# Separate steady-state instruction orders for batches 2 and up on the tensor, scalar and vector engines in the pipelined attention-plus-experts kernel

A Trainium2 kernel in raw Bass, reviewed for correctness before it was run.

## The reference

~~~python
import numpy as np
import jax
import jax.numpy as jnp
def _softmax(x, axis=-1):
    return jax.nn.softmax(x, axis=axis)
def _gelu(x):
    return jax.nn.gelu(x, approximate=True)
def _silu(x):
    return jax.nn.silu(x)
def _sigmoid(x):
    return jax.nn.sigmoid(x)
def _layernorm(x, axis=-1, eps=1e-05):
    m = jnp.mean(x, axis=axis, keepdims=True)
    v = jnp.var(x, axis=axis, keepdims=True)
    return (x - m) / jnp.sqrt(v + eps)
def _scatter_add(tgt, idx, src, axis=0):
    return tgt.at[idx].add(src)
def _segment_sum(src, seg, n):
    return jax.ops.segment_sum(src, seg, n)
kernel_name = 'mk_seq_preln_d1_jaxref_r8_f59ed2'
def setup_inputs(seed: int=0):
    np.random.seed(seed)
    _w = jnp.asarray
    def _L0_attn_setup():
        import jax, jax.numpy as jnp
        import numpy as np
        NUM_HEADS = 16
        def _stablemax3_s(x):
            pos = 1.0 + x * (1.0 + 0.5 * x * (1.0 + x / 3.0))
            neg = 1.0 / (1.0 - x * (1.0 - 0.5 * x * (1.0 - x / 3.0)))
            return jnp.where(x >= 0, pos, neg)
        def stablemax3(logits, axis=-1):
            logits = logits - jnp.max(logits, axis=axis, keepdims=True)
            s = _stablemax3_s(logits)
            return s / jnp.sum(s, axis=axis, keepdims=True)
        key = jax.random.key(seed)
        k1, k2, k3 = jax.random.split(key, 3)
        B, S, D = (2, 256, 128)
        x = jax.random.normal(k1, (B, S, D), dtype=jnp.float32)
        w_qkv = jax.random.normal(k2, (3 * D, D), dtype=jnp.float32) * 0.02
        w_out = jax.random.normal(k3, (D, D), dtype=jnp.float32) * 0.02
        b_out = jnp.zeros((D,), dtype=jnp.float32)
        return {'x': x, 'w_qkv': w_qkv, 'w_out': w_out, 'b_out': b_out}
    _L0_attn_in = _L0_attn_setup()
    def _L0_ffn_setup():
        import jax, jax.numpy as jnp
        import numpy as np
        B, S, D, F, E, K = (4, 256, 128, 512, 4, 2)
        key = jax.random.key(seed)
        k = jax.random.split(key, 6)
        x = jax.random.normal(k[0], (B, S, D), jnp.float32)
        router_w = jax.random.normal(k[1], (D, E), jnp.float32) * D ** (-0.5)
        router_b = jnp.zeros((E,), jnp.float32)
        w1 = jax.random.normal(k[2], (E, D, F), jnp.float32) * 0.02
        w3 = jax.random.normal(k[3], (E, D, F), jnp.float32) * 0.02
        w2 = jax.random.normal(k[4], (E, F, D), jnp.float32) * 0.02
        return {'x': x, 'router_w': router_w, 'router_b': router_b, 'w1': w1, 'w3': w3, 'w2': w2}
    _L0_ffn_in = _L0_ffn_setup()
    _d = {'L0_attn_x': _L0_attn_in['x'], 'L0_attn_w_qkv': _L0_attn_in['w_qkv'], 'L0_attn_w_out': _L0_attn_in['w_out'], 'L0_attn_b_out': _L0_attn_in['b_out'], 'L0_ffn_router_w': _L0_ffn_in['router_w'], 'L0_ffn_router_b': _L0_ffn_in['router_b'], 'L0_ffn_w1': _L0_ffn_in['w1'], 'L0_ffn_w3': _L0_ffn_in['w3'], 'L0_ffn_w2': _L0_ffn_in['w2']}
    _x0 = _d['L0_attn_x']
    _d['L0_attn_x'] = jax.random.normal(jax.random.fold_in(jax.random.key(seed), 1), (32, 256, 128), dtype=_x0.dtype)
    del _x0
    return _d
def reference(L0_attn_x, L0_attn_w_qkv, L0_attn_w_out, L0_attn_b_out, L0_ffn_router_w, L0_ffn_router_b, L0_ffn_w1, L0_ffn_w3, L0_ffn_w2):
    def _L0_attn_ref(x, w_qkv, w_out, b_out):
        import jax, jax.numpy as jnp
        import numpy as np
        NUM_HEADS = 16
        def _stablemax3_s(x):
            pos = 1.0 + x * (1.0 + 0.5 * x * (1.0 + x / 3.0))
            neg = 1.0 / (1.0 - x * (1.0 - 0.5 * x * (1.0 - x / 3.0)))
            return jnp.where(x >= 0, pos, neg)
        def stablemax3(logits, axis=-1):
            logits = logits - jnp.max(logits, axis=axis, keepdims=True)
            s = _stablemax3_s(logits)
            return s / jnp.sum(s, axis=axis, keepdims=True)
        B, S, D = x.shape
        H = NUM_HEADS
        hd = D // H
        scale = hd ** (-0.5)
        qkv = x @ w_qkv.T
        qkv = qkv.reshape(B, S, 3, H, hd)
        qkv = jnp.transpose(qkv, (2, 0, 3, 1, 4))
        q, k, v = (qkv[0], qkv[1], qkv[2])
        attn = jnp.einsum('bhsd,bhtd->bhst', q, k) * scale
        attn = stablemax3(attn, axis=-1)
        out = jnp.einsum('bhst,bhtd->bhsd', attn, v)
        out = jnp.transpose(out, (0, 2, 1, 3)).reshape(B, S, D)
        return out @ w_out.T + b_out
    def _L0_ffn_ref(x, router_w, router_b, w1, w3, w2):
        import jax, jax.numpy as jnp
        import numpy as np
        B, S, D, F, E, K = (4, 256, 128, 512, 4, 2)
        b, s, d = x.shape
        T = b * s
        e = router_w.shape[1]
        xf = x.reshape(T, d)
        logits = xf @ router_w + router_b
        probs = jax.nn.softmax(logits, axis=-1)
        top_p, top_i = jax.lax.top_k(probs, K)
        top_p = top_p / jnp.sum(top_p, axis=-1, keepdims=True)
        gates = jnp.zeros((T, e), xf.dtype).at[jnp.arange(T)[:, None], top_i].add(top_p)
        h = jax.nn.silu(jnp.einsum('td,edf->etf', xf, w1)) * jnp.einsum('td,edf->etf', xf, w3)
        expert_out = jnp.einsum('etf,efd->etd', h, w2)
        out = jnp.einsum('te,etd->td', gates, expert_out)
        return out.reshape(b, s, d)
    x = L0_attn_x
    x = x + _L0_attn_ref(_layernorm(x, axis=-1), L0_attn_w_qkv, L0_attn_w_out, L0_attn_b_out)
    x = x + _L0_ffn_ref(_layernorm(x, axis=-1), L0_ffn_router_w, L0_ffn_router_b, L0_ffn_w1, L0_ffn_w3, L0_ffn_w2)
    return x
_drawn_inputs = setup_inputs
def setup_inputs(seed=0):
    import zlib
    import numpy as np
    out = dict(_drawn_inputs(seed))
    spreads = {'L0_attn_b_out': (0.0, 0.1), 'L0_ffn_router_b': (0.0, 0.8)}
    factors = {'L0_attn_w_qkv': 8.0,
     'L0_attn_w_out': 8.0,
     'L0_ffn_router_w': 8.0,
     'L0_ffn_w1': 6.373,
     'L0_ffn_w3': 6.343,
     'L0_ffn_w2': 6.352}
    for name, (base, spread) in spreads.items():
        noise = np.random.default_rng([zlib.crc32(name.encode()), seed]).standard_normal(out[name].shape)
        drawn = base * np.exp(spread * noise) if base else spread * noise
        out[name] = jnp.asarray(drawn.astype(out[name].dtype))
    for name, factor in factors.items():
        out[name] = (out[name] * factor).astype(out[name].dtype)
    return out
~~~

## The kernel before

This version passed the check below.

Parts that the change does not touch are left out, as marked.

~~~python
import concourse.bass as bass
from concourse import mybir
from contextlib import ExitStack
def attention_then_experts_kernel(nc: bass.Bass, x: bass.AP, w_qkv: bass.AP, w_out: bass.AP, b_out: bass.AP,
                                  router_w: bass.AP, router_b: bass.AP, w1: bass.AP, w3: bass.AP, w2: bass.AP,
                                  out: bass.AP):
    F32 = mybir.dt.float32
    F32R = mybir.dt.float32r
    ALU = mybir.AluOpType
    ACT = mybir.ActivationFunctionType
    AX = mybir.AxisListType
    B, S, D = x.shape
    E, _, F = w1.shape
    H = 16
    HD = D // H
    SCALE = float(HD) ** -0.5
    EPS = 1e-5
    C = S // 128
    G = H // 4
    FB = F // 128
    NB = E * FB
    U = G * C
    TILE = 32
    TERMS = 4
    HALF = 64
    MROW = 124
    STEP = HALF // HD
    GP = H // 2
    UP = NB // 2
    scratch = nc.dram_tensor("qk_scratch", [4, 128, S], F32).ap()
    gate_scratch = nc.dram_tensor("gate_scratch", [128, C * E], F32).ap()
# ... lines 32 to 34 left out
    with ctx:
        def sb(name, shape, dt=F32):
            return ctx.enter_context(nc.sbuf_tensor(name, shape, dt))
        def sem(name):
            return ctx.enter_context(nc.semaphore(name))
# ... lines 40 to 104 left out
        sc = ctx.enter_context(nc.psum_tensor("sc", [128, 2, 4 * S], F32))
        banks = ctx.enter_context(nc.psum_tensor("banks", [128, 3, 2 * S], F32))
# ... lines 107 to 110 left out
        misc = ctx.enter_context(nc.psum_tensor("misc", [128, 512], F32))
# ... lines 112 to 202 left out
        stored = [sem(f"stored{i}") for i in range(2)]
        TILED = 16 * 2 * TERMS
        STACKED = 16 * 12
        RANK = 2 + E.bit_length() - 1
        GATE = 4
        def no(i, off):
            return 2 * i + off
        def has(i, off):
            return not isinstance(i, int) or 0 <= no(i, off) < B
        def after(eng, s, count):
            if not isinstance(count, int) or count > 0:
                eng.wait_ge(s, count)
        def pair_count(i, off, each):
            return (i + off // 2 + 1) * each
        def over_batches(eng, half_a, half_b):
            for n in range(-2, 4):
                half_a(n // 2, n % 2)
                half_b(n // 2, n % 2)
            with eng.Fori(2, B // 2 - 2) as i:
                for off in range(2):
                    half_a(i, off)
                    half_b(i, off)
            for n in range(B - 4, B):
                half_a(n // 2, n % 2)
                half_b(n // 2, n % 2)
        LATE = B - 2
# ... lines 229 to 237 left out
        def blank_stacks(eng, par):
            if par == 0:
                eng.wait_ge(xn_ok, 1)
            eng.memset(q_stack[par][:].bitcast(F32), 0.0).then_inc(blank[par], 1)
            eng.memset(k_pad[par][:].bitcast(F32), 0.0).then_inc(blank[par], 1)
# ... lines 243 to 355 left out
        def _(pool):
# ... lines 357 to 472 left out
            def drain():
# ... lines 474 to 482 left out
                pool.wait_ge(newton_step, 4 * k + 3)
                nc.gpsimd.tensor_tensor(newton[:, s], newton[:, s], three_halves[:, s], ALU.add).then_inc(newton_step, 1)
                pool.wait_ge(newton_step, 4 * k + 4)
                nc.gpsimd.tensor_tensor(rstd[:, s], rstd0[:, s], newton[:, s], ALU.mult).then_inc(rstd_ok, 1)
# ... lines 487 to 491 left out
                nc.gpsimd.tensor_tensor(above[:].rearrange("p c i j -> p (c i j)"),
                                        above[:].rearrange("p c i j -> p (c i j)"),
                                        equal[:].rearrange("p c i j -> p (c i j)"), ALU.add).then_inc(rank_step, 1)
                j, step = E // 2, 2
                while j:
                    pool.wait_ge(rank_step, RANK * m + step)
                    dst = above[:, :, :, 0:j] if j > 1 else rank[:].unsqueeze(3)
                    nc.gpsimd.tensor_tensor(dst, above[:, :, :, 0:j], above[:, :, :, j:2 * j],
                                            ALU.add).then_inc(rank_step, 1)
                    j, step = j // 2, step + 1
            over_batches(pool, first_half, second_half)
            drain()
        @block.scalar
        def _(act):
            def first_half(i, off):
                n = no(i, off)
                if has(i, off - 2):
                    act.preload_act_table_set("silu_and_others")
                def square(u):
                    if not has(i, off):
                        return
# ... lines 513 to 515 left out
                    nc.scalar.activation(w_sq[:, u % 2, :], distance_buf(n, u),
                                         ACT.Square).then_inc(sq_ok, 1)
                def silu(u):
                    if not has(i, off - 2):
                        return
# ... lines 521 to 525 left out
                if isinstance(i, int) and n == -1:
                    act.wait_ge(qk_stored, 16)
                    for r, part in enumerate((0, 0, 2, 2)):
                        nc.scalar.dma_start(tile_rows(q_tile, r), tile_part(part)).then_inc(tiled, 16)
                    act.wait_ge(blank[0], 2)
                    for r, part in enumerate((0, 0, 2, 2)):
                        nc.scalar.dma_start(stack_rows(q_stack[0], r), stack_part(part)).then_inc(stacked[0], 16)
                def values_copied():
                    m, par = n + 1, (off + 1) % 2
                    if isinstance(i, int) and m < 2:
                        act.wait_ge(consts_v, 3 + 2 * par)
                    act.wait_ge(v_full, m + 1)
                    after(act, pv_full, G * (m - 1))
                    nc.scalar.copy(v_pad[par][:, :, :, 16:16 + HD],
                                   misc[:, 0:C * D].rearrange("p (c h d) -> p c h d", c=C, d=HD)).then_inc(v_ok, 1)
                early = isinstance(i, int) and n == 1
                square(0)
                square(1)
                if early:
                    square(2)
                    square(3)
                    square(4)
                if has(i, off + 1):
                    values_copied()
                if has(i, off - 1):
                    act.wait_ge(pv_full, G * n)
                    after(act, oq_full, n - 1)
                    nc.scalar.copy(o_T[:], pv).then_inc(o_ok, 1)
                silu(1)
                if not early:
                    square(2)
                silu(2)
                if not early:
                    square(3)
                silu(3)
                if not early:
                    square(4)
                silu(4)
                square(5)
                if early:
                    square(6)
                if has(i, off - 1):
                    m = n - 1
                    act.wait_ge(attnT_full, m + 1)
                    after(act, res_full, m)
                    nc.scalar.copy(attn_T[:], misc[:, 0:S]).then_inc(attnT_ok, 1)
                silu(5)
                if not early:
                    square(6)
                silu(6)
                square(7)
                silu(7)
            def second_half(i, off):
                n = no(i, off)
                if has(i, off - 2) or n == -2:
                    act.preload_act_table_set("natural_log_exp_and_others")
                def high_weights(k, hi):
                    nc.scalar.copy(hi[:].rearrange("p e f -> p (e f)"),
                                   hid[:, NB // 2 * k:NB // 2 * (k + 1), :].rearrange("p n t -> p (n t)")
                                   ).then_inc(w_hi_ok, 1)
                def log_of(g):
                    act.wait_ge(poly_ok, U * n + C * (g + 1))
                    nc.scalar.activation(poly[:, C * g:C * (g + 1), :], poly[:, C * g:C * (g + 1), :], ACT.Ln,
                                         bias=two[:]).then_inc(ln_ok, 1)
                def weights_of(g):
                    act.wait_ge(ln_ok, G * n + g + 1)
                    nc.scalar.activation(poly[:, C * g:C * (g + 1), :], poly[:, C * g:C * (g + 1), :], ACT.Exp,
                                         scale=-1.0).then_inc(p_ok, 1)
                if has(i, off):
                    log_of(0)
                lo, hi = (0 if has(i, off - 1) else C), (2 * C if has(i, off + 2) else C)
                if lo < hi:
                    k = n + 2
                    s = slice(lo, hi)
                    act.wait_ge(agg_ok, k + 1)
                    nc.scalar.activation(ln_var[:, s], mean_var[:, s, 1], ACT.Ln, bias=eps_all[:, 0:1]).then_inc(lnv_ok, 1)
                    act.wait_ge(lnv_ok, k + 1)
                    after(act, rstd_ok, k)
                    nc.scalar.activation(rstd0[:, s], ln_var[:, s], ACT.Exp, scale=-0.5).then_inc(rstd0_ok, 1)
                if isinstance(i, int) and n == -1:
                    act.wait_ge(stacked[0], STACKED)
                    nc.scalar.dma_start(hid[:, 0:NB // 2, :].rearrange("p (e k) t -> p e (k t)", e=E),
                                        w1.rearrange("e d f -> d e f")).then_inc(ld_w1, 16)
                    nc.scalar.dma_start(hid[:, NB // 2:NB, :].rearrange("p (e k) t -> p e (k t)", e=E),
                                        w3.rearrange("e d f -> d e f")).then_inc(ld_w3, 16)
                    act.wait_ge(xnT_full, 2)
                    nc.scalar.copy(xn_T[:], misc[:, S:2 * S]).then_inc(xnT_ok, 1)
                    act.wait_ge(ld_w1, 16)
                    high_weights(0, w1_hi)
                for g in range(G):
                    if has(i, off) and g < G - 1:
                        log_of(g + 1)
                    if has(i, off):
                        weights_of(g)
                if has(i, off - 1):
                    m = n - 1
                    act.wait_ge(shift_ok, m + 1)
                    after(act, gates_ok, GATE * m)
                    nc.scalar.activation(exp_l[:], shifted[:], ACT.Exp).then_inc(exp_ok, 1)
                if isinstance(i, int) and n == 0:
                    act.wait_ge(ld_w3, 16)
                    high_weights(1, w3_hi)
            def drain():
                def silu(m, u):
                    k = UP * m + u
                    act.wait_ge(a_full, k + 1)
# ... lines 632 to 634 left out
                act.preload_act_table_set("silu_and_others")
                act.wait_ge(pv_full, G * B)
                act.wait_ge(oq_full, B - 1)
                nc.scalar.copy(o_T[:], pv).then_inc(o_ok, 1)
                silu(LATE, 0)
                silu(LATE, 1)
                act.wait_ge(attnT_full, B)
                act.wait_ge(res_full, B - 1)
                nc.scalar.copy(attn_T[:], misc[:, 0:S]).then_inc(attnT_ok, 1)
                silu(LATE, 2)
                silu(LATE, 3)
# ... lines 646 to 657 left out
                act.wait_ge(shift_ok, m + 1)
                act.wait_ge(gates_ok, GATE * m)
                nc.scalar.activation(exp_l[:], shifted[:], ACT.Exp).then_inc(exp_ok, 1)
            act.wait_ge(consts_v, 1)
# ... lines 662 to 665 left out
        def _(dve):
# ... lines 667 to 669 left out
                by_part = misc[:].rearrange("p (s d) -> p s d", s=4)
                for part, factor in ((0, 1.0), (1, -SCALE), (2, 1.0), (3, 1.0)):
                    nc.vector.tensor_scalar(proj_T[:, part, :], by_part[:, part, :], factor, None,
                                            ALU.mult).then_inc(proj_ok, 1)
            def blank_values(par):
                nc.vector.memset(v_pad[par][:], 0.0).then_inc(consts_v, 1)
                dve.wait_ge(consts_v, 2 + 2 * par)
                nc.vector.memset(v_pad[par][:, :, :, 16 + HD], 1.0).then_inc(consts_v, 1)
            def input_statistics(m):
                dve.wait_ge(x_loaded, 16 * (m + 1))
                for c in range(C):
                    nc.vector.bn_stats(stats[:, C + c, :], x_in[:, c, :])
            def first_half(i, off):
                n = no(i, off)
                def hidden(u):
                    k = UP * (n - 2) + u
                    dve.wait_ge(b_full, k + 1)
                    dve.wait_ge(silu_ok, k + 1)
                    if u == 0:
                        after(dve, down_full, n - 2)
                    nc.vector.tensor_tensor(hid[:, 2 * u:2 * u + 2, :].rearrange("p a t -> p (a t)"),
                                            silu_a[:, u % 2, :], b_bank[u], ALU.mult).then_inc(hid_ok, 1)
                def polynomial(u):
                    k = U * n + u
                    dve.wait_ge(sq_ok, k + 1)
                    if u % C == 0:
                        after(dve, pv_full, G * (n - 1) + u // C + 1)
                    nc.vector.scalar_tensor_tensor(poly[:, u, :], w_sq[:, u % 2, :], 3.0,
                                                   distance_buf(n, u),
                                                   ALU.add, ALU.mult).then_inc(poly_ok, 1)
                if isinstance(i, int) and n == -2:
                    input_statistics(0)
                if isinstance(i, int) and n == -1:
                    dve.wait_ge(ld_bias, 16 * 3)
                def normalized():
                    m = n - 1
                    by_head = misc[:].rearrange("p (a j b e) -> p a j b e", a=C * G // 2, j=4, e=16)
                    dve.wait_ge(oq_full, m + 1)
                    nc.vector.reciprocal(den_r[:], misc[:].rearrange("p (h e) -> p h e", e=16)[:, :, HD]).then_inc(den_ok, 1)
                    dve.wait_ge(den_ok, m + 1)
                    after(dve, attnT_full, m)
                    den = den_r[:].rearrange("p (a j b) -> p a j b", a=C * G // 2, j=4)
                    for k in range(2):
                        last = nc.vector.tensor_tensor(
                            attn[:].rearrange("p c (a b j d) -> p (c a) j b d", a=2, b=2, j=4)[:, :, :, k, :],
                            by_head[:, :, :, k, 0:HD],
                            den[:, :, :, k].unsqueeze(3).to_broadcast([128, C * G // 2, 4, HD]), ALU.mult)
                    last.then_inc(attn_ok, 1)
                def attention_added():
                    m, par = n - 1, (off - 1) % 2
                    dve.wait_ge(res_full, m + 1)
                    dve.wait_ge(xres_ok, m + 1)
                    after(dve, stored[par], pair_count(i, off - 3, 16))
                    for c in range(C):
                        nc.vector.tensor_tensor(y_acc[par][:, c, :], misc[:, c * D:(c + 1) * D],
                                                x_resb[:, c, :], ALU.add).then_inc(y_ok, 1)
                for u in range(U):
                    if u == 0 and has(i, off - 2):
                        hidden(0)
                    if u == U - 1 and has(i, off - 1):
                        attention_added()
                    if has(i, off):
                        polynomial(u)
                    if 0 < u < U - 2 and has(i, off - 2):
                        hidden(u)
                    if u == (4 if isinstance(i, int) and n == 1 else 3) and has(i, off - 1):
                        normalized()
                if has(i, off - 2):
                    hidden(U - 2)
                    hidden(U - 1)
            def second_half(i, off):
                n = no(i, off)
                def router_T():
                    m = n - 1
                    dve.wait_ge(xn2T_full, m + 1)
                    after(dve, xn2_lo_ok, m)
                    after(dve, lg_full, m)
                    nc.vector.tensor_copy(xn2_T[:], misc[:, 0:S]).then_inc(xn2_out, 1)
                def statistics():
                    lo, hi = (0 if has(i, off - 1) else C), (2 * C if has(i, off + 2) else C)
                    k = n + 2
                    if lo < hi:
                        if has(i, off - 1):
                            dve.wait_ge(y_ok, C * n)
                        after(dve, xn_ok, min(n + 2, B) if isinstance(i, int) else n + 2)
                        after(dve, xn2_ok, n - 1)
                        for c in range(C if has(i, off - 1) else 0):
                            nc.vector.bn_stats(stats[:, c, :], y_acc[(off - 1) % 2][:, c, :])
                        nc.vector.drain()
                        for s in range(lo, hi):
                            last = nc.vector.bn_aggr(mean_var[:, s, :], stats[:, s, :])
                        last.then_inc(agg_ok, 1)
                def scores_max(u):
                    dve.wait_ge(s_full, U * (n + 1) + u + 1)
                    by_row = mx[:].rearrange("p c (j g) -> p j c g", j=2)
                    nc.vector.tensor_reduce(by_row[:, :, :, u], score_buf[u].rearrange("p (j c t) -> p j c t", j=2, c=C),
                                            AX.X, ALU.min, negate=True).then_inc(s_used, 1)
                def queries_and_keys_copied():
                    m = n + 2
                    dve.wait_ge(qk_full, m + 1)
                    if isinstance(i, int) and m == 0:
                        nc.vector.tensor_copy(qk_split[:, 0, :], misc[:]).then_inc(qk_hi_ok, 1)
                        dve.wait_ge(qk_hi_ok, 1)
                        nc.vector.tensor_tensor(qk_split[:, 1, :], misc[:], qk_split[:, 0, :].bitcast(F32),
# ... lines 774 to 776 left out
                    nc.vector.tensor_copy(qk[:], qk_out_of(m)).then_inc(qk_out, 1)
                def queries_T():
                    m = n + 2
                    dve.wait_ge(xnT_full, m + 1)
                    after(dve, v_full, m)
                    nc.vector.tensor_copy(xn_T[:], misc[:, S:2 * S]).then_inc(xnT_ok, 1)
                def experts_added():
                    m, par = n - 2, off % 2
                    dve.wait_ge(down_full, m + 1)
                    nc.vector.tensor_tensor(y_acc[par][:], up_b[:, 0:C * D].rearrange("p (c d) -> p c d", c=C), y_acc[par][:], ALU.add).then_inc(acc_ok, 1)
                def biased_logits():
                    m = n - 1
                    dve.wait_ge(lg_full, m + 1)
# ... lines 790 to 793 left out
                    last.then_inc(lg_ok, 1)
                def shifted_logits():
                    m = n - 1
                    dve.wait_ge(lg_ok, m + 1)
# ... lines 798 to 800 left out
                    nc.vector.tensor_tensor(shifted[:], logits[:], top_l[:].unsqueeze(2).to_broadcast([128, C, E]),
                                            ALU.subtract).then_inc(shift_ok, 1)
                def split_maxima():
                    m = n + 1
                    rows = mx[:].rearrange("p c (j g) -> p c j g", j=2)
                    dve.wait_ge(s_used, U * (m + 1))
                    after(dve, mT_full, m)
                    nc.vector.tensor_scalar(mx_split[:, :, :, 0, :], rows, 1.0, None, ALU.add).then_inc(mx_hi_ok, 1)
                    dve.wait_ge(mx_hi_ok, m + 1)
                    nc.vector.scalar_tensor_tensor(mx_split[:, :, :, 1, :], rows, 1.0,
                                                   mx_split[:, :, :, 0, :].bitcast(F32), ALU.add,
                                                   ALU.subtract).then_inc(mx_ok, 1)
                def maxima_out():
                    m = n + 1
                    dve.wait_ge(mT_full, m + 1)
                    after(dve, m_stacked[off % 2], pair_count(i, off, 16))
                    nc.vector.tensor_copy(m_split[:], misc[0:2 * H, 0:S]).then_inc(m_ok, 1)
                def compare():
                    for c in range(C):
                        l_j = logits[:, c, :].unsqueeze(1).to_broadcast([128, E, E])
# ... lines 821 to 823 left out
                    last.then_inc(compared, 1)
                def gate_step(k):
                    m, par = n - 1, (off - 1) % 2
                    if k == 0:
# ... lines 828 to 830 left out
                    if k == 1:
                        dve.wait_ge(gates_ok, GATE * m + 1)
                        op = nc.vector.tensor_reduce(chosen_sum[:], chosen[:], AX.X, ALU.add)
                    if k == 2:
                        dve.wait_ge(gates_ok, GATE * m + 2)
                        op = nc.vector.reciprocal(chosen_r[:], chosen_sum[:])
                    if k == 3:
                        dve.wait_ge(gates_ok, GATE * m + 3)
                        after(dve, gates_out, 16 * (m - 1))
                        op = nc.vector.tensor_tensor(gates[par][:], chosen[:],
                                                     chosen_r[:].unsqueeze(2).to_broadcast([128, C, E]), ALU.mult)
                    op.then_inc(gates_ok, 1)
                statistics()
                if isinstance(i, int) and n == -2:
                    projections()
                    dve.wait_ge(rstd_ok, 1)
                    for c in range(C):
                        last = nc.vector.tensor_scalar(xn[:, c, :], x_in[:, c, :], mean_var[:, C + c, 0:1],
                                                       rstd[:, C + c:C + c + 1], ALU.subtract, ALU.mult)
                    last.then_inc(xn_ok, 1)
                    queries_T()
                    blank_values(0)
                    queries_and_keys_copied()
                    blank_values(1)
                    input_statistics(1)
# ... lines 856 to 879 left out
                if has(i, off + 3):
                    input_statistics(n + 3)
            def drain():
                m, k, par = B - 1, B + 2, (B - 1) % 2
                def hidden(b, u):
                    dve.wait_ge(b_full, UP * b + u + 1)
                    dve.wait_ge(silu_ok, UP * b + u + 1)
# ... lines 887 to 890 left out
                    nc.vector.tensor_tensor(hid[:, 2 * u:2 * u + 2, :].rearrange("p a t -> p (a t)"),
                                            silu_a[:, u % 2, :], late_set(b, u)[1], ALU.mult).then_inc(hid_ok, 1)
                def normalized():
                    by_head = misc[:].rearrange("p (a j b e) -> p a j b e", a=C * G // 2, j=4, e=16)
                    dve.wait_ge(oq_full, B)
                    nc.vector.reciprocal(den_r[:], misc[:].rearrange("p (h e) -> p h e", e=16)[:, :, HD]).then_inc(den_ok, 1)
                    dve.wait_ge(den_ok, B)
                    dve.wait_ge(attnT_full, B - 1)
                    den = den_r[:].rearrange("p (a j b) -> p a j b", a=C * G // 2, j=4)
                    for b in range(2):
# ... lines 901 to 904 left out
                    last.then_inc(attn_ok, 1)
                def attention_added():
                    dve.wait_ge(res_full, B)
                    dve.wait_ge(xres_ok, B)
                    dve.wait_ge(stored[par], 16 * (B // 2 - 1))
# ... lines 910 to 1009 left out
        def _(pe):
# ... lines 1011 to 1043 left out
            def up(u, dst, hi, lo, full, operand=(xn2_hi[:], xn2_lo[:])):
# ... lines 1045 to 1048 left out
                last.then_inc(full, 1)
            def up_a_unit(i, off, u):
                m = no(i, off)
                after(pe, silu_ok, UP * m + u)
                if u == 0:
                    pe.wait_ge(xn2_lo_ok, m + 1)
                up(u, up_a, w1_hi, w1_lo, a_full)
            def up_b_unit(i, off, u):
                m = no(i, off)
                if u < 3:
                    after(pe, hid_ok, UP * m + u)
                elif u == 3:
                    pe.wait_ge(o_ok, min(m + 2, B) if isinstance(i, int) else m + 2)
                else:
                    pe.wait_ge(hid_ok, UP * m + u - 1)
# ... lines 1064 to 1067 left out
            def late_operand(m):
                return (xn2_hi[:], xn2_lo[:]) if m == LATE else (q_tile[:, 0, :], q_tile[:, 1, :])
            def late_up_a(m, u):
                if m == LATE and u < 3:
                    pe.wait_ge(poly_ok, U * B)
# ... lines 1073 to 1076 left out
                up(u, late_set(m, u)[0], w1_hi, w1_lo, a_full, late_operand(m))
            def late_up_b(m, u):
                if m > LATE or u > 2:
                    pe.wait_ge(hid_ok, late_used(m, u))
                up(u, late_set(m, u)[1], w3_hi, w3_lo, b_full, late_operand(m))
            def distances(i, off, u):
                m, par = no(i, off), off % 2
                if u == 0:
                    pe.wait_ge(s_used, U * (m + 1))
                    pe.wait_ge(stacked[par], pair_count(i, off, STACKED))
                    pe.wait_ge(m_stacked[par], pair_count(i, off, 16))
                    if isinstance(i, int) and 0 <= m < 2:
                        pe.wait_ge(ones_in[par], 32)
# ... lines 1090 to 1098 left out
                        last = nc.tensor.matmul(dst[:, at:at + S], k_pad[par][:, u, j, c * 128:(c + 1) * 128],
                                                q_stack[par][:, u, :], start=True, stop=True)
                last.then_inc(w_full, 1)
            def first_half(i, off):
                n = no(i, off)
                def ups(u):
                    if has(i, off - 2):
                        up_a_unit(i, off - 2, u)
                        up_b_unit(i, off - 2, u)
                def distance(u):
                    if has(i, off):
                        distances(i, off, u)
                distance(0)
                distance(1)
                if has(i, off + 1):
                    m = n + 1
                    if isinstance(i, int) and m == 0:
                        pe.wait_ge(qk_ok, 1)
                    else:
                        pe.wait_ge(qk_out, m)
                    for c in range(C):
                        last = nc.tensor.matmul(misc[:, c * D:(c + 1) * D], xn_T[:, c * 128:(c + 1) * 128],
                                                proj_T[:, 2, :], start=True, stop=True)
                    last.then_inc(v_full, 1)
                def spares(count):
                    if isinstance(i, int) and 0 <= n <= 1:
                        spare_products(up_b if n == 0 else banks[:, 2, :], count)
                def values_T():
                    if not has(i, off - 1):
                        return
                    m = n - 1
                    pe.wait_ge(o_ok, m + 1)
                    if has(i, off + 1):
                        pe.wait_ge(v_ok, n + 2)
# ... lines 1133 to 1136 left out
                    for c in range(C):
                        for a in range(G // 2):
                            at = (c * G // 2 + a) * 128
                            last = nc.tensor.transpose(misc[:, at:at + 128], o_T[:, a, c * 128:(c + 1) * 128], ident[:])
                    last.then_inc(oq_full, 1)
                def attention_T():
                    if not has(i, off - 1):
                        return
                    m = n - 1
                    pe.wait_ge(attn_ok, m + 1)
                    for c in range(C):
                        last = nc.tensor.transpose(misc[:, c * 128:(c + 1) * 128], attn[:, c, :], ident[:])
                    last.then_inc(attnT_full, 1)
                def output_projection():
                    if not has(i, off - 1):
                        return
                    m = n - 1
                    pe.wait_ge(attnT_ok, m + 1)
                    for c in range(C):
                        last = nc.tensor.matmul(misc[:, c * D:(c + 1) * D], attn_T[:, c * 128:(c + 1) * 128],
                                                proj_T[:, 3, :], start=True, stop=True)
                    last.then_inc(res_full, 1)
                if isinstance(i, int) and n == 1:
                    distance(2)
                    weighted_values(i, off - 1, 1)
                    distance(3)
                    weighted_values(i, off - 1, 2)
                    distance(4)
                    weighted_values(i, off - 1, 3)
                    distance(5)
                    values_T()
                    distance(6)
                    spares(2)
                    distance(7)
                    attention_T()
# ... lines 1172 to 1203 left out
            def second_half(i, off):
# ... lines 1205 to 1208 left out
                def scores(g):
# ... lines 1210 to 1213 left out
                    else:
                        if g == 1 and has(i, off - 2):
                            pe.wait_ge(hid_ok, UP * (n - 1))
                        if g == 1 and has(i, off - 1):
                            pe.wait_ge(o_ok, n)
                        pe.wait_ge(s_used, U * m + 2 * g - 1)
                    for c in range(C):
                        for h in range(4):
# ... lines 1222 to 1225 left out
                            if c == C - 1 and h % 2:
                                op.then_inc(s_full, 1)
                def down(c, e):
                    if not has(i, off - 2):
                        return
# ... lines 1231 to 1241 left out
                    if e == E - 1 and c == C - 1:
                        last.then_inc(down_full, 1)
                def score(g):
                    if has(i, off + 1):
                        scores(g)
                def router_operand():
                    m = n - 1
                    pe.wait_ge(xn2_ok, m + 1)
                    pe.wait_ge(y_ok, C * (m + 1))
                    for c in range(C):
                        last = nc.tensor.transpose(misc[:, c * 128:(c + 1) * 128], xn2[:, c, :], ident[:])
                    last.then_inc(xn2T_full, 1)
                def queries_operand():
                    m = n + 2
                    pe.wait_ge(xn_ok, m + 1)
                    after(pe, v_ok, m)
                    if has(i, off - 1):
# ... lines 1259 to 1261 left out
                    last.then_inc(xnT_full, 1)
                def router_logits():
                    m = n - 1
                    pe.wait_ge(xn2_out, m + 1)
# ... lines 1266 to 1269 left out
                    last.then_inc(lg_full, 1)
                def maxima_T():
                    pe.wait_ge(mx_ok, n + 2)
                    if has(i, off - 1):
# ... lines 1274 to 1276 left out
                                                   mx_split[:, c].rearrange("p j h g -> p (j h g)").bitcast(F32), ident[:])
                    last.then_inc(mT_full, 1)
                def queries_and_keys():
                    m = n + 2
                    pe.wait_ge(xnT_ok, m + 1)
                    if has(i, off + 1) and not (isinstance(i, int) and m == 1):
                        pe.wait_ge(m_ok, n + 2)
                    dst = qk_out_of(m)
                    nc.tensor.matmul(dst[:, 0:S], proj_T[:, 0, :], xn_T[:], start=True, stop=True)
                    nc.tensor.matmul(dst[:, S:2 * S], proj_T[:, 1, :], xn_T[:], start=True,
                                     stop=True).then_inc(qk_full, 1)
                filling = isinstance(i, int) and -1 <= n <= 1
                if isinstance(i, int) and n == -1:
                    spare_products(up_b, 18)
                score(0)
                if filling:
                    spare_products(up_b, 4)
                down(0, 0)
                down(0, 1)
                down(0, 2)
                score(1)
                if filling:
                    spare_products(up_b, 4)
                down(0, 3)
                down(1, 0)
# ... lines 1302 to 1341 left out
                if has(i, off) and not (isinstance(i, int) and n == 0):
                    weighted_values(i, off, 2)
            def drain():
                m = B - 1
                def ups(b, u):
                    late_up_a(b, u)
                    late_up_b(b, u)
                def down(b, e):
                    pe.wait_ge(hid_ok, UP * b + FB // 2 * (e + 1) + (1 if b == LATE and e == 0 else 0))
                    if b == LATE and e == E - 1:
                        pe.wait_ge(lg_ok, B)
# ... lines 1353 to 1409 left out
_INS = ['L0_attn_x', 'L0_attn_w_qkv', 'L0_attn_w_out', 'L0_attn_b_out', 'L0_ffn_router_w', 'L0_ffn_router_b',
        'L0_ffn_w1', 'L0_ffn_w3', 'L0_ffn_w2']
_OUTS = [((32, 256, 128), 'float32')]
def kernel(**inputs):
# ... lines 1414 to 1419 left out
    for name in _INS:
        a = _np.ascontiguousarray(inputs[name])
        arrays[f"in_{name}_dram"] = a
        args.append(nc.dram_tensor(f"in_{name}_dram", a.shape, _mybir.dt.from_np(a.dtype), kind="ExternalInput").ap())
    for i, (shape, dtype) in enumerate(_OUTS):
        dt = _mybir.dt.from_np(_np.dtype(dtype))
        args.append(nc.dram_tensor(f"out_{i}_dram", shape, dt, kind="ExternalOutput").ap())
# ... lines 1427 to 1431 left out
~~~

## The change

For every batch from the third on, including those in the dynamic loop, the change gives the tensor, scalar and vector engines each a hand-written order of work in place of the general conditional order. The residual add of the attention output moves from the end of the first half to the second half, between score maxima, and the layer-norm statistics are split into `sums` and `means`. Logs, exponentials, expert up-projections and down-projections are interleaved so that the engines wait less on one another. The first four trips (n = -2 to 1) keep the old order.

~~~diff
--- before.py
+++ after.py
@@ -211,8 +211,10 @@
             return not isinstance(i, int) or 0 <= no(i, off) < B
         def after(eng, s, count):
             if not isinstance(count, int) or count > 0:
                 eng.wait_ge(s, count)
+        def settled(n):
+            return not isinstance(n, int) or n >= 2
         def pair_count(i, off, each):
             return (i + off // 2 + 1) * each
         def over_batches(eng, half_a, half_b):
             for n in range(-2, 4):
@@ -537,21 +539,47 @@
                     act.wait_ge(v_full, m + 1)
                     after(act, pv_full, G * (m - 1))
                     nc.scalar.copy(v_pad[par][:, :, :, 16:16 + HD],
                                    misc[:, 0:C * D].rearrange("p (c h d) -> p c h d", c=C, d=HD)).then_inc(v_ok, 1)
+                def values_T_copied():
+                    act.wait_ge(pv_full, G * n)
+                    after(act, oq_full, n - 1)
+                    nc.scalar.copy(o_T[:], pv).then_inc(o_ok, 1)
+                def attention_T_copied():
+                    m = n - 1
+                    act.wait_ge(attnT_full, m + 1)
+                    after(act, res_full, m)
+                    nc.scalar.copy(attn_T[:], misc[:, 0:S]).then_inc(attnT_ok, 1)
                 early = isinstance(i, int) and n == 1
                 square(0)
                 square(1)
+                if settled(n):
+                    silu(1)
+                    values_T_copied()
+                    square(2)
+                    if has(i, off + 1):
+                        values_copied()
+                    silu(2)
+                    square(3)
+                    silu(3)
+                    square(4)
+                    silu(4)
+                    square(5)
+                    silu(5)
+                    square(6)
+                    attention_T_copied()
+                    silu(6)
+                    square(7)
+                    silu(7)
+                    return
                 if early:
                     square(2)
                     square(3)
                     square(4)
                 if has(i, off + 1):
                     values_copied()
                 if has(i, off - 1):
-                    act.wait_ge(pv_full, G * n)
-                    after(act, oq_full, n - 1)
-                    nc.scalar.copy(o_T[:], pv).then_inc(o_ok, 1)
+                    values_T_copied()
                 silu(1)
                 if not early:
                     square(2)
                 silu(2)
@@ -564,12 +592,9 @@
                 square(5)
                 if early:
                     square(6)
                 if has(i, off - 1):
-                    m = n - 1
-                    act.wait_ge(attnT_full, m + 1)
-                    after(act, res_full, m)
-                    nc.scalar.copy(attn_T[:], misc[:, 0:S]).then_inc(attnT_ok, 1)
+                    attention_T_copied()
                 silu(5)
                 if not early:
                     square(6)
                 silu(6)
@@ -592,8 +617,11 @@
                     nc.scalar.activation(poly[:, C * g:C * (g + 1), :], poly[:, C * g:C * (g + 1), :], ACT.Exp,
                                          scale=-1.0).then_inc(p_ok, 1)
                 if has(i, off):
                     log_of(0)
+                if settled(n):
+                    log_of(1)
+                    log_of(2)
                 lo, hi = (0 if has(i, off - 1) else C), (2 * C if has(i, off + 2) else C)
                 if lo < hi:
                     k = n + 2
                     s = slice(lo, hi)
@@ -611,9 +639,17 @@
                     act.wait_ge(xnT_full, 2)
                     nc.scalar.copy(xn_T[:], misc[:, S:2 * S]).then_inc(xnT_ok, 1)
                     act.wait_ge(ld_w1, 16)
                     high_weights(0, w1_hi)
+                if settled(n):
+                    weights_of(0)
+                    weights_of(1)
+                    log_of(3)
+                    weights_of(2)
+                    weights_of(3)
                 for g in range(G):
+                    if settled(n):
+                        break
                     if has(i, off) and g < G - 1:
                         log_of(g + 1)
                     if has(i, off):
                         weights_of(g)
@@ -678,8 +714,17 @@
             def input_statistics(m):
                 dve.wait_ge(x_loaded, 16 * (m + 1))
                 for c in range(C):
                     nc.vector.bn_stats(stats[:, C + c, :], x_in[:, c, :])
+            def attention_added(i, off):
+                n = no(i, off)
+                m, par = n - 1, (off - 1) % 2
+                dve.wait_ge(res_full, m + 1)
+                dve.wait_ge(xres_ok, m + 1)
+                after(dve, stored[par], pair_count(i, off - 3, 16))
+                for c in range(C):
+                    nc.vector.tensor_tensor(y_acc[par][:, c, :], misc[:, c * D:(c + 1) * D],
+                                            x_resb[:, c, :], ALU.add).then_inc(y_ok, 1)
             def first_half(i, off):
                 n = no(i, off)
                 def hidden(u):
                     k = UP * (n - 2) + u
@@ -714,21 +759,27 @@
                             attn[:].rearrange("p c (a b j d) -> p (c a) j b d", a=2, b=2, j=4)[:, :, :, k, :],
                             by_head[:, :, :, k, 0:HD],
                             den[:, :, :, k].unsqueeze(3).to_broadcast([128, C * G // 2, 4, HD]), ALU.mult)
                     last.then_inc(attn_ok, 1)
-                def attention_added():
-                    m, par = n - 1, (off - 1) % 2
-                    dve.wait_ge(res_full, m + 1)
-                    dve.wait_ge(xres_ok, m + 1)
-                    after(dve, stored[par], pair_count(i, off - 3, 16))
-                    for c in range(C):
-                        nc.vector.tensor_tensor(y_acc[par][:, c, :], misc[:, c * D:(c + 1) * D],
-                                                x_resb[:, c, :], ALU.add).then_inc(y_ok, 1)
+                if settled(n):
+                    hidden(0)
+                    polynomial(0)
+                    polynomial(1)
+                    hidden(1)
+                    polynomial(2)
+                    hidden(2)
+                    polynomial(3)
+                    normalized()
+                    for u in range(4, U):
+                        polynomial(u)
+                        hidden(u - 1)
+                    hidden(U - 1)
+                    return
                 for u in range(U):
                     if u == 0 and has(i, off - 2):
                         hidden(0)
                     if u == U - 1 and has(i, off - 1):
-                        attention_added()
+                        attention_added(i, off)
                     if has(i, off):
                         polynomial(u)
                     if 0 < u < U - 2 and has(i, off - 2):
                         hidden(u)
@@ -744,22 +795,25 @@
                     dve.wait_ge(xn2T_full, m + 1)
                     after(dve, xn2_lo_ok, m)
                     after(dve, lg_full, m)
                     nc.vector.tensor_copy(xn2_T[:], misc[:, 0:S]).then_inc(xn2_out, 1)
+                lo, hi = (0 if has(i, off - 1) else C), (2 * C if has(i, off + 2) else C)
+                def sums():
+                    if has(i, off - 1):
+                        dve.wait_ge(y_ok, C * n)
+                    for c in range(C if has(i, off - 1) else 0):
+                        nc.vector.bn_stats(stats[:, c, :], y_acc[(off - 1) % 2][:, c, :])
+                def means():
+                    after(dve, xn_ok, min(n + 2, B) if isinstance(i, int) else n + 2)
+                    after(dve, xn2_ok, n - 1)
+                    nc.vector.drain()
+                    for s in range(lo, hi):
+                        last = nc.vector.bn_aggr(mean_var[:, s, :], stats[:, s, :])
+                    last.then_inc(agg_ok, 1)
                 def statistics():
-                    lo, hi = (0 if has(i, off - 1) else C), (2 * C if has(i, off + 2) else C)
-                    k = n + 2
                     if lo < hi:
-                        if has(i, off - 1):
-                            dve.wait_ge(y_ok, C * n)
-                        after(dve, xn_ok, min(n + 2, B) if isinstance(i, int) else n + 2)
-                        after(dve, xn2_ok, n - 1)
-                        for c in range(C if has(i, off - 1) else 0):
-                            nc.vector.bn_stats(stats[:, c, :], y_acc[(off - 1) % 2][:, c, :])
-                        nc.vector.drain()
-                        for s in range(lo, hi):
-                            last = nc.vector.bn_aggr(mean_var[:, s, :], stats[:, s, :])
-                        last.then_inc(agg_ok, 1)
+                        sums()
+                        means()
                 def scores_max(u):
                     dve.wait_ge(s_full, U * (n + 1) + u + 1)
                     by_row = mx[:].rearrange("p c (j g) -> p j c g", j=2)
                     nc.vector.tensor_reduce(by_row[:, :, :, u], score_buf[u].rearrange("p (j c t) -> p j c t", j=2, c=C),
@@ -839,8 +893,40 @@
                         after(dve, gates_out, 16 * (m - 1))
                         op = nc.vector.tensor_tensor(gates[par][:], chosen[:],
                                                      chosen_r[:].unsqueeze(2).to_broadcast([128, C, E]), ALU.mult)
                     op.then_inc(gates_ok, 1)
+                if settled(n):
+                    if has(i, off + 1):
+                        scores_max(0)
+                    attention_added(i, off)
+                    if has(i, off + 1):
+                        scores_max(1)
+                    sums()
+                    if has(i, off + 1):
+                        scores_max(2)
+                    means()
+                    if has(i, off + 1):
+                        for u in range(3, U - 1):
+                            scores_max(u)
+                    router_T()
+                    if has(i, off + 1):
+                        scores_max(U - 1)
+                        split_maxima()
+                    experts_added()
+                    if has(i, off + 1):
+                        maxima_out()
+                    if has(i, off + 2):
+                        queries_T()
+                    biased_logits()
+                    compare()
+                    shifted_logits()
+                    if has(i, off + 2):
+                        queries_and_keys_copied()
+                    for k in range(GATE):
+                        gate_step(k)
+                    if has(i, off + 3):
+                        input_statistics(n + 3)
+                    return
                 statistics()
                 if isinstance(i, int) and n == -2:
                     projections()
                     dve.wait_ge(rstd_ok, 1)
@@ -1107,11 +1193,11 @@
                         up_b_unit(i, off - 2, u)
                 def distance(u):
                     if has(i, off):
                         distances(i, off, u)
-                distance(0)
-                distance(1)
-                if has(i, off + 1):
+                def values():
+                    if not has(i, off + 1):
+                        return
                     m = n + 1
                     if isinstance(i, int) and m == 0:
                         pe.wait_ge(qk_ok, 1)
                     else:
@@ -1155,8 +1241,39 @@
                     for c in range(C):
                         last = nc.tensor.matmul(misc[:, c * D:(c + 1) * D], attn_T[:, c * 128:(c + 1) * 128],
                                                 proj_T[:, 3, :], start=True, stop=True)
                     last.then_inc(res_full, 1)
+                if settled(n):
+                    distance(0)
+                    values()
+                    distance(1)
+                    weighted_values(i, off - 1, 3)
+                    ups(1)
+                    distance(2)
+                    up_a_unit(i, off - 2, 2)
+                    distance(3)
+                    up_b_unit(i, off - 2, 2)
+                    up_a_unit(i, off - 2, 3)
+                    distance(4)
+                    values_T()
+                    up_a_unit(i, off - 2, 4)
+                    distance(5)
+                    up_b_unit(i, off - 2, 3)
+                    up_b_unit(i, off - 2, 4)
+                    up_a_unit(i, off - 2, 5)
+                    distance(6)
+                    attention_T()
+                    up_a_unit(i, off - 2, 6)
+                    distance(7)
+                    up_b_unit(i, off - 2, 5)
+                    up_a_unit(i, off - 2, 7)
+                    up_b_unit(i, off - 2, 6)
+                    up_b_unit(i, off - 2, 7)
+                    output_projection()
+                    return
+                distance(0)
+                distance(1)
+                values()
                 if isinstance(i, int) and n == 1:
                     distance(2)
                     weighted_values(i, off - 1, 1)
                     distance(3)
@@ -1285,8 +1402,40 @@
                     nc.tensor.matmul(dst[:, 0:S], proj_T[:, 0, :], xn_T[:], start=True, stop=True)
                     nc.tensor.matmul(dst[:, S:2 * S], proj_T[:, 1, :], xn_T[:], start=True,
                                      stop=True).then_inc(qk_full, 1)
                 filling = isinstance(i, int) and -1 <= n <= 1
+                if settled(n):
+                    score(0)
+                    down(0, 0)
+                    down(0, 1)
+                    score(1)
+                    down(0, 2)
+                    down(0, 3)
+                    down(1, 0)
+                    score(2)
+                    down(1, 1)
+                    down(1, 2)
+                    score(3)
+                    down(1, 3)
+                    router_operand()
+                    weighted_values(i, off, 0)
+                    weighted_values(i, off, 1)
+                    if has(i, off + 2):
+                        queries_operand()
+                    if has(i, off + 1):
+                        maxima_T()
+                    up_a_unit(i, off - 1, 0)
+                    router_logits()
+                    if has(i, off + 2):
+                        queries_and_keys()
+                    if isinstance(i, int) and n == B - 1:
+                        up_b_unit(i, off - 1, 0)
+                        late_up_a(LATE, 1)
+                        late_up_b(LATE, 1)
+                    weighted_values(i, off, 2)
+                    if not (isinstance(i, int) and n == B - 1):
+                        up_b_unit(i, off - 1, 0)
+                    return
                 if isinstance(i, int) and n == -1:
                     spare_products(up_b, 18)
                 score(0)
                 if filling:
~~~

## The check

The check is the build for the chip, then a run in the instruction-level simulator with its race detector on. The run must end, and the outputs must be finite and agree with the reference within bounds. The ways it can end:

A. it passes
B. a data race: two accesses to the same memory (SBUF, PSUM or DRAM) that nothing orders, a PSUM bank conflict among them
C. a semaphore race: a wait that different increments can meet, or an increment or clear that is not ordered with a wait and can change what the wait sees
D. deadlock or hang: instructions wait on each other for ever, whether the build finds the cycle, the simulator stops, or the run times out
E. NaN or inf turns up in an output or on the way
F. wrong values: finite, but they differ from the reference by more than the check allows
G. a read of memory that was never written or still holds another tile's data, or an access out of bounds
H. the build refuses the kernel: no space, an operand or instruction that the hardware rules do not allow, or a check of the builder such as low-precision accumulation
I. the chip stops the program with an error

## The review, before the run

**Coverage of trips.** `settled(n)` holds for n = 2, 3, for the symbolic trips 4..27, and for 28..31. Each settled path issues every old step once: eight `distance`, eight `down`, four `score`, `weighted_values` 3 then 0, 1, 2, and units 1..7 in the first half with unit 0 in the second. `silu(0)` is in neither visible order. `hidden(0)` needs it, so it must sit in the omitted lines above the branch. `agg_ok`, `ln_ok`, `p_ok`, `y_ok` and `s_used` keep their counts per batch.

**Deadlock, first half.**
- PE `up_a` unit u waits for silu u-1. `up_b` 4, 5, 6, 7 wait for hidden 2, 3, 4, 5, and `up_b` 3 waits for `o_ok`.
- If distances alternate over two buffers, distance u waits for polynomial u-2.
- ACT issues silu(5) after square(5). It needs hidden(3), which DVE places after polynomial(4).
- `normalized` needs `values_T`, which follows distance(4) and so polynomial(2); that is already issued.
- The chain closes with no cycle.

**Deadlock, second half.**
- `attention_added` needs `res_full`, issued before `score(0)`.
- Score(1) needs one `s_used`, and score(3) needs five; scores_max(0..4) do not depend on the router.
- `router_T` comes before scores_max(7), but PE issues `router_operand` ahead of anything that could need the eighth maximum.
- ACT's `agg_ok` wait depends on DVE and on score(1), besides work issued earlier such as Pool's `xn_ok`. No cycle.

**Bank `misc`.**
- The order is values, ACT copy (`v_ok`), `values_T`, `normalized` (`attn_ok`), `attention_T`, ACT copy (`attnT_ok`), projection, `attention_added`.
- The moved add stays safe because `router_operand` has `pe.wait_ge(y_ok, C * (m + 1))`.
- `queries_and_keys` waits for `xnT_ok` and `m_ok`, so both earlier readers are done. It does not wait for `lg_ok`. That is safe only if the logits live in another bank; the drain's `lg_ok` wait before a `down` suggests `up_b`. The omitted lines leave a small doubt.

**Statistics.** `sums` now writes `stats` before the `xn_ok` and `xn2_ok` waits. In the code shown only DVE reads `stats`. `mean_var`, which other engines read, is still written after those waits and after `nc.vector.drain()`. `sums` waits for `y_ok`, so its read of `y_acc` is ordered.

**ACT.** Logs run 0, 1, 2, 3 and each exponential waits for `G * n + g + 1`. `poly` is not rewritten until `pv_full` allows it. Safe.

**Numerics and shapes.** No operand or dtype changes. `down` finishes c = 0 before c = 1, so the two accumulation groups in one bank stay separate.

**Least trusted: the logits on DVE.** The settled order is `biased_logits()`, `compare()`, `shifted_logits()`.
- `biased_logits` writes `logits` and ends with `last.then_inc(lg_ok, 1)`.
- `compare` opens directly with `for c in range(C):` and reads `logits[:, c, :]`. Its three omitted lines are just enough for the other broadcast and the two comparisons.
- The only DVE wait on this semaphore visible in the second half is `dve.wait_ge(lg_ok, m + 1)` inside `shifted_logits`, which now runs after `compare`.
- Nothing between the write and the read waits or drains. At n = 2, `lg_ok` must reach 2 before `logits` is complete, and `compare` never asks.

Program order on VectorE does not close this. The Trainium skill's page "VectorE: DVE Perf Modes" says that a same-engine read-after-write needs a semaphore and can read stale data without one. The rest of the kernel follows that rule: `den_ok` before `den_r` is used, `s_used` and then `mx_hi_ok` inside `split_maxima`, and the drain before `bn_aggr`; it also waits on `consts_v` between two memsets. The earlier version passed, which suggests `shifted_logits` came first there and its wait covered `compare`. The race detector should report the unordered write and read of `logits`.

Chances: A 20%, B 68%, C 2%, D 5%, E 0.5%, F 3%, G 0.5%, H 0.5%, I 0.5%.

Forecast: B

## The result

The version failed with a data race.

~~~text
RaceCondition: Single-core race (core 0)
READ(logits) without proper synchronization with prior op WRITE(logits) which is DVE instruction #150, but this READ is only synchronized with DVE instructions through #147.
Prior Instruction I-2524 : DVE TensorTensor wait:S[gates_ok]>=4 out=[dt.float32@logits_set:[[8, 128], [1, 4]]] in=[dt.float32@banks_set+256:[[1536, 128], [1, 4]], dt.float32@router_b_all_set:[[4, 128], [1, 4]]] op=AluOpType.add 
Current Instruction I-2526 : DVE TensorTensor out=[dt.float32@above_set:[[32, 128], [1, 16]]] in=[dt.float32@logits_set:[[8, 128], [0, 4], [1, 4]], dt.float32@logits_set:[[8, 128], [1, 4], [0, 4]]] op=AluOpType.is_gt 
~~~

## The repair

A later version passed the same check. Against the failing version:

~~~diff
--- before.py
+++ after.py
@@ -797,21 +797,21 @@
                     after(dve, lg_full, m)
                     nc.vector.tensor_copy(xn2_T[:], misc[:, 0:S]).then_inc(xn2_out, 1)
                 lo, hi = (0 if has(i, off - 1) else C), (2 * C if has(i, off + 2) else C)
                 def sums():
                     if has(i, off - 1):
                         dve.wait_ge(y_ok, C * n)
                     for c in range(C if has(i, off - 1) else 0):
                         nc.vector.bn_stats(stats[:, c, :], y_acc[(off - 1) % 2][:, c, :])
                 def means():
+                    nc.vector.drain()
                     after(dve, xn_ok, min(n + 2, B) if isinstance(i, int) else n + 2)
                     after(dve, xn2_ok, n - 1)
-                    nc.vector.drain()
                     for s in range(lo, hi):
                         last = nc.vector.bn_aggr(mean_var[:, s, :], stats[:, s, :])
                     last.then_inc(agg_ok, 1)
                 def statistics():
                     if lo < hi:
                         sums()
                         means()
                 def scores_max(u):
                     dve.wait_ge(s_full, U * (n + 1) + u + 1)
@@ -911,20 +911,20 @@
                     if has(i, off + 1):
                         scores_max(U - 1)
                         split_maxima()
                     experts_added()
                     if has(i, off + 1):
                         maxima_out()
                     if has(i, off + 2):
                         queries_T()
                     biased_logits()
+                    shifted_logits()
                     compare()
-                    shifted_logits()
                     if has(i, off + 2):
                         queries_and_keys_copied()
                     for k in range(GATE):
                         gate_step(k)
                     if has(i, off + 3):
                         input_statistics(n + 3)
                     return
                 statistics()
                 if isinstance(i, int) and n == -2:
~~~

## Which parts matter

Each of these was run through the same check:

- only the part of the repair at lines 806 to 808 (from `after(dve, xn_ok, min(n + 2, B) if isinstance(i, int) else n + 2)`) of the failing version: failed with a data race, as before
- only the part of the repair at lines 920 to 921 (from `compare()`) of the failing version: passed the check

## Why

**The fault.** The new settled branch of the vector engine's second half runs three steps in this order:

- `biased_logits()`
- `compare()`
- `shifted_logits()`

`biased_logits` writes `logits` and puts its one increment on the final write with `last.then_inc(lg_ok, 1)`. `compare` then reads `logits[:, c, :]` with no wait of its own. The wait that orders these reads, `dve.wait_ge(lg_ok, m + 1)`, is the first wait in `shifted_logits`. In this order it comes after the reads.

**How the message comes about.** The prior instruction, I-2524, is the bias add. It writes four columns of `logits` from `banks` and `router_b_all`. The current instruction, I-2526, is the `is_gt` in `compare`. It reads those four columns through two broadcasts and carries no wait.

The write is DVE instruction #150, while the read is only known to follow DVE instructions through #147. A write numbered above 147 is therefore unordered with it. Being earlier in VectorE's own program does not count as order for these two instructions.

The add prints `wait:S[gates_ok]>=4`. If the omitted lines of `biased_logits` wait for `GATE * m`, as ScalarE does before `exp_l`, then `GATE` = 4 gives m = 1. With `m = n - 1` that is n = 2, the first trip for which `settled(n)` is true. The trip n = 1 handled m = 0 in the old order and was not reported.

**The repair.** It makes two edits, and the runs of the parts separate them.

- Moving `shifted_logits()` ahead of `compare()` passes the check on its own. The engine now waits for `lg_ok` to reach m + 1 before it issues any comparison. The increment sits on the last bias add, and VectorE's queue is in order, so both adds are covered. This is a real cure: a completion wait now stands between the writes and every read in `compare`, and nothing was hidden from the detector.
- Moving `nc.vector.drain()` to the top of `means` fails with a data race, as before, when applied alone. It concerns `stats` and `mean_var`, not `logits`. In both positions the drain lies between `bn_stats` and `bn_aggr`, and the check passes without the move.

The rest of the rewrite is not implicated. With only the two calls swapped, the new orders on PE, ScalarE and VectorE, the relocated `attention_added` and the split into `sums` and `means` all pass.

**What stays open.** The old order for trips below n = 2 lies in omitted lines. That the earlier version passed is consistent with `shifted_logits` preceding `compare` there, but the text does not show it. Which instruction is #147 is not shown. Giving `compare` its own `dve.wait_ge(lg_ok, m + 1)`, with `m = n - 1`, should work as well (not run). Nothing shown says why the drain was moved.

## On a chip

Harm is possible but not shown: the page "VectorE: DVE Perf Modes" measures stale same-engine reads without a semaphore, and a stale `logits` here would rank experts on old values. The same page found that one intervening DVE op removed the staleness, and the gap between I-2524 and I-2526, with C = 2, suggests the second bias add lies between them. The order would then rest on timing, with no guarantee from the code.

## The review in hindsight

The review was right in cause, place and letter. The deciding step was to follow `lg_ok` from its increment in `biased_logits` to its only visible second-half wait, then observe that the wait sits in `shifted_logits`, "which now runs after `compare`". It then refused to let program order on VectorE stand in for a wait, and supported that with the kernel's own habits, such as `den_ok` and `mx_hi_ok`. Its count of 2 for `lg_ok` at n = 2 agrees with the `gates_ok` value of 4 in the message.

Its conclusion that the omitted lines of `compare` hold no wait was drawn from their number, three, and the message bears it out: I-2526 prints no wait.

Its doubt about the logits' bank is partly answered too, since the add reads `banks_set+256` and not `misc`. Whether that slice is `up_b` remains unprinted.

One omission: it cited the skill page for stale reads without adding that the same page found one intervening DVE op enough to remove them. That does not affect the forecast, because the check demands order; it bears on how likely harm on a chip is, which the review did not judge.

## What to carry to other kernels

When steps on one engine are reordered, list for each step the waits it relies on but does not contain. A reader may have been covered by a wait inside the step that used to run before it, and moving that step takes the cover away. On VectorE, program order alone does not order a write and a later read of the same tile, so check every producer and reader pair for a wait from which the producer's completion follows, or an explicit drain instruction, between them; the pipeline flush after each op does not count as one. Do this afresh for each copy of the schedule, because a new branch for later trips does not inherit the waits of the old one.
